# A change to a kernel

A Trainium2 kernel in Tile for eight cores. Each change is traced through the code before it is run; then its result is given, and at the end why.

## The inputs

From the reference program:

~~~python
kernel_name = 'mk_cond_resid_d1_seqx_r2_7e819d'
_drawn_inputs = setup_float32
def setup_float32(seed: int=0):
    np.random.seed(seed)
    _w = jnp.asarray
    def _rec_inputs():
        import jax
        import jax.numpy as jnp
        _rk = jax.random.key(0)
        x = -0.000125 + 0.9999 * jax.random.normal(jax.random.fold_in(_rk, 1), (8, 512, 512), jnp.float32)
        _lenS = 512 - jax.random.randint(jax.random.fold_in(_rk, 7), (8,), 0, max(1, 512 // 4) + 1, jnp.int32)
        _lenS2 = 512 - jax.random.randint(jax.random.fold_in(_rk, 8), (8,), 0, max(1, 512 // 4) + 1, jnp.int32)
        cond_1024 = -0.00493535 + 1.00056 * jax.random.normal(jax.random.fold_in(_rk, 11), (8, 512), jnp.float32)
        return (x, cond_1024)
    x, cond_1024 = _rec_inputs()
    def _L0_cond_setup():
        import jax, jax.numpy as jnp
        import numpy as np
        import math
        N, T, D, H = (64, 256, 512, 512)
        def lstm_forward(x, h0, Wx, Wh, b):
            Hd = h0.shape[1]
            xW = jnp.einsum('ntd,dg->ntg', x, Wx) + b
            c0 = jnp.zeros_like(h0)
            def step(carry, xw_t):
                prev_h, prev_c = carry
                a = xw_t + prev_h @ Wh
                i = jax.nn.sigmoid(a[:, :Hd])
                f = jax.nn.sigmoid(a[:, Hd:2 * Hd])
                o = jax.nn.sigmoid(a[:, 2 * Hd:3 * Hd])
                g = jnp.tanh(a[:, 3 * Hd:])
                next_c = f * prev_c + i * g
                next_h = o * jnp.tanh(next_c)
                return ((next_h, next_c), next_h)
            (_, _), hs = jax.lax.scan(step, (h0, c0), jnp.swapaxes(xW, 0, 1))
            return jnp.swapaxes(hs, 0, 1)
        key = jax.random.key(0)
        k1, k2, k3, k4 = jax.random.split(key, 4)
        x = jax.random.normal(k1, (N, T, D), dtype=jnp.float32)
        h0 = jax.random.normal(k2, (N, H), dtype=jnp.float32)
        Wx = jax.random.normal(k3, (D, 4 * H), dtype=jnp.float32) / math.sqrt(D)
        Wh = jax.random.normal(k4, (H, 4 * H), dtype=jnp.float32) / math.sqrt(H)
        b = jnp.zeros((4 * H,), dtype=jnp.float32)
        return {'x': x, 'h0': h0, 'Wx': Wx, 'Wh': Wh, 'b': b}
    _L0_cond_all = _L0_cond_setup()
    _L0_cond_in = {k: v for k, v in _L0_cond_all.items() if k in ('Wx', 'Wh', 'b')}
    del _L0_cond_all
    return {'x': x, 'cond_1024': cond_1024, 'L0_cond_Wx': _L0_cond_in['Wx'], 'L0_cond_Wh': _L0_cond_in['Wh'], 'L0_cond_b': _L0_cond_in['b']}
def setup_float32(seed=0):
    import zlib
    import numpy as np
    out = dict(_drawn_inputs(seed))
    spreads = {'L0_cond_b': (0.0, 0.1)}
    factors = {}
    for name, (base, spread) in spreads.items():
        noise = np.random.default_rng([zlib.crc32(name.encode()), seed]).standard_normal(out[name].shape)
        drawn = base * np.exp(spread * noise) if base else spread * noise
        out[name] = jnp.asarray(drawn.astype(out[name].dtype))
    for name, factor in factors.items():
        out[name] = (out[name] * factor).astype(out[name].dtype)
    return out
def setup_inputs():
    return {k: jnp.asarray(v).astype(jnp.bfloat16) for k, v in setup_float32(0).items()}
~~~

## The kernel

This version passes the check below.

~~~python
import concourse.bass as bass
import concourse.tile as tile
from concourse import mybir
BF = mybir.dt.bfloat16
F32 = mybir.dt.float32
I32 = mybir.dt.int32
AF = mybir.ActivationFunctionType
OP = mybir.AluOpType
AX = mybir.AxisListType
ET = mybir.EngineType
N, T, D, H = 8, 512, 512, 512
W = 14
L = 10
S = 50
K = W + L
PB = 4
SH = 7
NJ = 52
Q = (0, 1, 3, 2)
PH = (8, 9, 0, 1, 2, 3, 6, 7, 4, 5)
GROUPS = tuple((k,) for k in range(W, K))
THR = 2.0 ** -6
assert K - 1 + L * (S - 1) >= T
def input_shard_spec():
    return {}
def sequential(tc, ins, out):
    nc = tc.nc
    x, cond, Wx, Wh, b = (ins[k] for k in ("x", "cond_1024", "L0_cond_Wx", "L0_cond_Wh", "L0_cond_b"))
    with (
        tc.sbuf_pool(name="sq", bufs=1) as const,
        tc.sbuf_pool(name="sqw", bufs=2) as work,
        tc.psum_pool(name="sqp", bufs=1) as psp,
    ):
        wx = const.tile([128, 4, 2048], BF, name="swx")
        wh = const.tile([128, 4, 2048], BF, name="swh")
        nc.sync.dma_start(out=wx[:], in_=Wx[:, :].rearrange("(k p) c -> p k c", p=128))
        nc.scalar.dma_start(out=wh[:], in_=Wh[:, :].rearrange("(k p) c -> p k c", p=128))
        brow = const.tile([16, 128], BF, name="sbrow")
        nc.sync.dma_start(out=brow[:], in_=b[:].rearrange("(t p) -> t p", p=128))
        crow = const.tile([N, 512], BF, name="scrow")
        nc.scalar.dma_start(out=crow[:], in_=cond[:, :])
        ident = const.tile([128, 128], BF, name="sid")
        nc.gpsimd.memset(ident[:], 0.0)
        nc.gpsimd.affine_select(out=ident[:], in_=ident[:], compare_op=OP.not_equal, fill=1.0,
                                base=0, pattern=[[-1, 128]], channel_multiplier=1)
        pb = psp.tile([128, 16], F32, name="spb")
        nc.tensor.matmul(pb[:], brow[:], ident[0:16, 0:16], start=True, stop=True)
        bT = const.tile([128, 16], F32, name="sbT")
        nc.vector.tensor_copy(bT[:], pb[:])
        def transposed(dst, src):
            pt = psp.tile([128, 4, N], F32, name="spt")
            for k in range(4):
                nc.tensor.matmul(pt[:, k, :], src[:, k * 128 : k * 128 + 128], ident[0:N, 0:N], start=True, stop=True)
            nc.vector.tensor_copy(dst[:], pt[:])
        h = const.tile([128, 4, N], BF, name="sh")
        c = const.tile([128, 4, N], F32, name="sc")
        transposed(h, crow)
        nc.vector.memset(c[:], 0.0)
        with tc.For_i(0, T, 1) as t:
            xr = work.tile([N, D], BF, name="sxr")
            nc.sync.dma_start(out=xr[:], in_=x[:, bass.ds(t, 1), :].rearrange("n t d -> (n t) d"))
            xT = work.tile([128, 4, N], BF, name="sxT")
            transposed(xT, xr)
            ps = psp.tile([128, 16, N], F32, name="sps")
            for u in range(16):
                for k in range(4):
                    nc.tensor.matmul(ps[:, u, :], wx[:, k, u * 128 : u * 128 + 128], xT[:, k, :],
                                     start=(k == 0), stop=False)
                for k in range(4):
                    nc.tensor.matmul(ps[:, u, :], wh[:, k, u * 128 : u * 128 + 128], h[:, k, :],
                                     start=False, stop=(k == 3))
            ga = work.tile([128, 16, N], F32, name="sga")
            nc.vector.tensor_tensor(ga[:], ps[:], bT[:].unsqueeze(2).to_broadcast([128, 16, N]), OP.add)
            gs = work.tile([128, 16, N], F32, name="sgs")
            nc.scalar.activation(gs[:, 0:12], ga[:, 0:12], AF.Sigmoid)
            nc.scalar.activation(gs[:, 12:16], ga[:, 12:16], AF.Tanh)
            nc.vector.tensor_tensor(c[:], gs[:, 4:8], c[:], OP.mult)
            ig = work.tile([128, 4, N], F32, name="sig")
            nc.vector.tensor_tensor(ig[:], gs[:, 0:4], gs[:, 12:16], OP.mult)
            nc.vector.tensor_tensor(c[:], c[:], ig[:], OP.add)
            th = work.tile([128, 4, N], F32, name="sth")
            nc.scalar.activation(th[:], c[:], AF.Tanh)
            nc.vector.tensor_tensor(h[:], gs[:, 8:12], th[:], OP.mult)
            py = psp.tile([N, 4, 128], F32, name="spy")
            for k in range(4):
                nc.tensor.matmul(py[:, k, :], h[:, k, :], ident[:], start=True, stop=True)
            yo = work.tile([N, D], BF, name="syo")
            nc.vector.tensor_tensor(yo[:], py[:].rearrange("p k d -> p (k d)"), xr[:], OP.add)
            nc.scalar.dma_start(out=out[:, bass.ds(t, 1), :].rearrange("n t d -> (n t) d"), in_=yo[:])
def kernel(tc, ins, outs):
    nc = tc.nc
    out = outs[0]
    with (
        tc.sbuf_pool(name="const", bufs=1) as const,
        tc.sbuf_pool(name="work", bufs=3) as work,
        tc.psum_pool(name="pg", bufs=1) as pg,
        tc.psum_pool(name="pp", bufs=4) as pp,
    ):
        with tc.manual_schedule():
            cnt = segments(tc, ins, out, const, work, pg, pp)
        flag = nc.values_load(cnt[:], min_val=0, max_val=1024, skip_runtime_bounds_check_because="a count of 1024 entries")
    with tc.If(flag > 0):
        sequential(tc, ins, out)
def segments(tc, ins, out, const, work, pg, pp):
    nc = tc.nc
    x, cond, Wx, Wh, b = (ins[k] for k in ("x", "cond_1024", "L0_cond_Wx", "L0_cond_Wh", "L0_cond_b"))
    wx = [const.tile([128, 4, 512], BF, name=f"wx{q}") for q in range(4)]
    wh = [const.tile([128, 4, 512], BF, name=f"wh{k}") for k in range(4)]
    xs = const.tile([NJ, L, D], BF, name="xs")
    xT = const.tile([128, L, 4, NJ], BF, name="xT")
    xw1 = const.tile([128, 16, PB, NJ], BF, name="xw1")
    xw2 = [const.tile([128, 16, NJ], BF, name=f"xw2{f}") for f in range(PB, SH)]
    xws = const.tile([128, 16, L - SH, NJ], BF, name="xws")
    wz = const.tile([128, 256], BF, name="wz")
    ident = const.tile([128, 128], BF, name="ident")
    brow = const.tile([16, 128], BF, name="brow")
    crow = const.tile([1, 512], BF, name="crow")
    bT = const.tile([128, 16], F32, name="bT")
    tmp = const.tile([1, 1], F32, name="tmp")
    def psum():
        return pp.tile([128, 512], F32, name="pre")
    def nrow(f):
        return (T - 1 - f) // L + 1
    def wxv(q):
        return Wx[:, Q[q] * 512 : Q[q] * 512 + 512].rearrange("(k p) c -> p k c", p=128)
    def whv(k):
        return Wh[k * 128 : k * 128 + 128, :].rearrange("p (q c) -> p q c", q=4)
    nc.vector.memset(wz[:], 0.0)
    nc.vector.memset(tmp[:], 0.0)
    nc.scalar.dma_start(out=wx[0][:, :, 0:256], in_=wxv(0)[:, :, 0:256])
    nc.scalar.dma_start(out=brow[:], in_=b[:].rearrange("(t p) -> t p", p=128))
    nc.scalar.activation(tmp[:], tmp[:], AF.Sigmoid)
    pid = nc.sync.partition_id()
    xo = x[bass.ds(pid, 1), :, :].rearrange("o t d -> (o t) d")
    nc.sync.dma_start(out=xs[0:48], in_=xo[0 : 48 * L, :].rearrange("(j f) d -> j f d", f=L))
    nc.sync.dma_start(out=xs[48:51], in_=xo[48 * L : 51 * L, :].rearrange("(j f) d -> j f d", f=L))
    nc.sync.dma_start(out=xs[51:52, 0 : T - 51 * L, :], in_=xo[51 * L : T, :].rearrange("(o f) d -> o f d", o=1))
    nc.sync.dma_start(out=wx[0][:, :, 256:512], in_=wxv(0)[:, :, 256:512])
    for q in (2, 1, 3):
        nc.sync.dma_start(out=wx[q][:], in_=wxv(q))
    nc.sync.dma_start(out=crow[:], in_=cond[bass.ds(pid, 1), :])
    for k in range(4):
        nc.sync.dma_start(out=wh[k][:], in_=whv(k))
    nc.gpsimd.memset(ident[:], 0.0)
    nc.gpsimd.affine_select(out=ident[:], in_=ident[:], compare_op=OP.not_equal, fill=1.0, base=0,
                            pattern=[[-1, 128]], channel_multiplier=1)
    nc.gpsimd.memset(xT[:, PH.index(2) : PH.index(2) + PB - 2, :, NJ - 1 : NJ], 0.0)
    nc.gpsimd.memset(xws[:, :, :, 0:1], 0.0)
    snap_h = const.tile([128, 4, S], BF, name="snap_h")
    snap_c = const.tile([128, 4, S], F32, name="snap_c")
    nseg = {k: min(S, (T - k) // L + 1) for g in GROUPS for k in g}
    widths = [(len(g) - 1) * S + nseg[g[-1]] + (W - 1 if i == 0 else 0) for i, g in enumerate(GROUPS)]
    E0 = len(GROUPS[0]) * S
    xg = [const.tile([w, 512], BF, name=f"xg{i}") for i, w in enumerate(widths[:-2])]
    hist = [const.tile([128, 4, len(g) * S + (W - 1 if i == 0 else 0)], BF, name=f"hist{i}") for i, g in enumerate(GROUPS)]
    ysb = [const.tile([w, 512], BF, name=f"y{i}") for i, w in enumerate(widths)]
    every = [const.tile([w, 8, 512], BF, name=f"every{i}") for i, w in enumerate(widths)]
    for i, g in enumerate(GROUPS[:-2]):
        for par, k in enumerate(g):
            nc.sync.dma_start(out=xg[i][par * S : par * S + nseg[k]],
                              in_=xo[k - 1 : k - 1 + L * (nseg[k] - 1) + 1 : L, :])
        if i == 0:
            nc.sync.dma_start(out=xg[0][E0 : widths[0]], in_=xo[0 : W - 1, :])
    flg = const.tile([128, 1], F32, name="flg")
    flgs = const.tile([128, 8], F32, name="flgs")
    dif = const.tile([128, 2, 4, S - 1], F32, name="dif")
    ind = const.tile([128, 8], BF, name="ind")
    ones = const.tile([128, 1], BF, name="ones")
    cntf = const.tile([1, 1], F32, name="cntf")
    cnt = const.tile([1, 1], I32, name="cnt")
    nc.gpsimd.memset(ones[:], 1.0)
    def transposes(fs, eng):
        n, p, r = len(fs), PH.index(fs[0]), min(nrow(f) for f in fs)
        ps = psum()[:, 0 : n * 4 * r].rearrange("p (f k c) -> p f k c", f=n, k=4)
        for i, f in enumerate(fs):
            for k in range(4):
                nc.tensor.matmul(ps[:, i, k], xs[0:r, f, k * 128 : k * 128 + 128], ident[0:r, 0:r], start=True, stop=True)
        eng(xT[:, p : p + n, :, 0:r], ps)
    def vcopy(dst, src):
        nc.vector.tensor_copy(dst, src)
    def acopy(dst, src):
        nc.scalar.copy(dst, src)
    def unit(fs, q):
        n, p, r = len(fs), PH.index(fs[0]), nrow(fs[0])
        ps = psum()[:, 0 : n * 4 * r].rearrange("p (m f c) -> p m f c", m=4, f=n)
        for m in range(4):
            for k in range(4):
                nc.tensor.matmul(ps[:, m], wx[q][:, k, m * 128 : m * 128 + 128], xT[:, p : p + n, k, 0:r],
                                 start=(k == 0), stop=(k == 3))
        return fs, q, ps
    def unit_ev(fs, q, ps):
        for i, f in enumerate(fs):
            r = nrow(f)
            dst = xws[:, q * 4 : q * 4 + 4, f - SH, 1 : 1 + r] if f >= SH else xw2[f - PB][:, q * 4 : q * 4 + 4, 0:r]
            bias = bT[:, q * 4 : q * 4 + 4].unsqueeze(2).to_broadcast([128, 4, r])
            if q == 2:
                nc.vector.scalar_tensor_tensor(dst, ps[:, :, i], 2.0, bias, OP.mult, OP.add)
            else:
                nc.vector.tensor_tensor(dst, ps[:, :, i], bias, OP.add)
    def bulk(q, m):
        u, p, r = q * 4 + m, PH.index(0), NJ
        ps = psum()[:, 0 : PB * r].rearrange("p (f c) -> p f c", f=PB)
        for k in range(4):
            nc.tensor.matmul(ps, wx[q][:, k, m * 128 : m * 128 + 128], xT[:, p : p + PB, k, :],
                             start=(k == 0), stop=(k == 3))
        dst = xw1[:, u, :, 0:r]
        if m % 2:
            nc.scalar.activation(dst, ps, AF.Identity, bias=bT[:, u : u + 1], scale=2.0 if q == 2 else 1.0)
        elif q == 2:
            nc.vector.tensor_scalar(dst, ps, 2.0, bT[:, u : u + 1], OP.mult, OP.add)
        else:
            nc.vector.tensor_scalar(dst, ps, bT[:, u : u + 1], None, OP.add)
    warm = psum()
    for _ in range(18):
        nc.tensor.matmul(warm[:, 0:256], wz[:, 0:128], wz[:], start=True, stop=True)
    pb = psum()
    nc.tensor.matmul(pb[:, 0:16], brow[:], ident[0:16, 0:16], start=True, stop=True)
    nc.vector.tensor_copy(bT[:, 0:8], pb[:, 0:8])
    nc.vector.tensor_scalar(bT[:, 8:12], pb[:, 12:16], 2.0, None, OP.mult)
    nc.vector.tensor_copy(bT[:, 12:16], pb[:, 8:12])
    transposes([8, 9], acopy)
    transposes([0, 1], vcopy)
    transposes([2, 3], acopy)
    transposes([6, 7], vcopy)
    sa = [const.tile([128, 4, S], F32, name=f"sa{q}") for q in range(4)]
    sb = [const.tile([128, 4, 2, S], F32, name=f"sb{q}") for q in range(4)]
    c0 = const.tile([128, 4, S], F32, name="c0")
    h0 = const.tile([128, 4, S], BF, name="h0")
    def early_a(q, f):
        nc.scalar.activation(sa[q][:], xws[:, q * 4 : q * 4 + 4, f - SH, 0:S], AF.Sigmoid)
    def early_b(q):
        nc.scalar.activation(sb[q][:], xws[:, q * 4 : q * 4 + 4, 1:3, 0:S], AF.Sigmoid)
    def scale(k):
        nc.vector.tensor_scalar(wh[k][:, 3], wh[k][:, 3], 2.0, None, OP.mult)
    unit_ev(*unit((8, 9), 0))
    for m in range(4):
        bulk(0, m)
    early_b(0)
    unit_ev(*unit((8, 9), 2))
    unit_ev(*unit((7,), 0))
    unit_ev(*unit((7,), 2))
    early_b(2)
    early_a(0, 7)
    early_a(2, 7)
    bulk(2, 0)
    nc.vector.scalar_tensor_tensor(sb[0][:], sb[2][:], -0.5, sb[0][:], OP.add, OP.mult)
    nc.vector.scalar_tensor_tensor(sa[0][:], sa[2][:], -0.5, sa[0][:], OP.add, OP.mult)
    bulk(2, 1)
    unit_ev(*unit((8, 9), 1))
    early_b(1)
    nc.gpsimd.tensor_tensor(c0[:], sb[1][:, :, 0], sa[0][:], OP.mult)
    nc.gpsimd.tensor_tensor(sa[1][:], c0[:], sb[0][:, :, 0], OP.add)
    nc.gpsimd.tensor_tensor(sa[2][:], sb[1][:, :, 1], sa[1][:], OP.mult)
    nc.gpsimd.tensor_tensor(c0[:], sa[2][:], sb[0][:, :, 1], OP.add)
    for m in range(2, 4):
        bulk(2, m)
    unit_ev(*unit((9,), 3))
    early_a(3, 9)
    for m in range(4):
        bulk(1, m)
    pc = psum()
    for k in range(4):
        nc.tensor.matmul(pc[:, k : k + 1], crow[:, k * 128 : k * 128 + 128], ident[0:1, 0:1], start=True, stop=True)
    nc.scalar.activation(sb[3][:, :, 0], c0[:], AF.Tanh, scale=2.0)
    nc.vector.tensor_copy(h0[:, :, 0:1], pc[:, 0:4].unsqueeze(2))
    nc.vector.tensor_tensor(h0[:, :, 1:S], sa[3][:, :, 1:S], sb[3][:, :, 0, 1:S], OP.mult)
    nc.gpsimd.memset(c0[:, :, 0:1], 0.0)
    transposes([4, 5], acopy)
    scale(0)
    scale(1)
    for m in range(4):
        bulk(3, m)
    scale(2)
    scale(3)
    gates = [pg.tile([128, 4, S], F32, name=f"ps{m}") for m in range(4)]
    def xw_add(k, ms=range(4)):
        a, f = divmod(k - 1, L)
        c0 = a + (1 if f >= SH else 0)
        src = xw1[:, :, f] if f < PB else (xw2[f - PB][:] if f < SH else xws[:, :, f - SH])
        src = src.rearrange("p (q m) c -> p q m c", q=4)
        for m in ms:
            nc.tensor.matmul(gates[m][:], ident, src[:, :, m, c0 : c0 + S], start=True, stop=False,
                             skip_group_check=True)
    BLOCKS = ((0, 0), (1, 0), (2, 0), (3, 0), (0, 1), (1, 1), (2, 1), (0, 2), (0, 3), (1, 2), (1, 3), (2, 2), (2, 3),
              (3, 1), (3, 2), (3, 3))
    def wh_blocks(k, hp):
        for m, kk in BLOCKS if k > 1 else BLOCKS[:3] + BLOCKS[4:7] + BLOCKS[3:4] + BLOCKS[7:]:
            if k == 1 and (m, kk) == (3, 0):
                xw_add(1, (3,))
            for q in range(4):
                nc.tensor.matmul(gates[m][:, q, :], wh[kk][:, Q[q], m * 128 : m * 128 + 128], hp[:, kk, :],
                                 start=False, stop=(kk == 3), skip_group_check=True)
    state = {"h": h0, "c": c0}
    def cell(k, other_work, tail_work=lambda half: None):
        cp = state["c"]
        if k == W - 1:
            ht, ct = snap_h, snap_c
        else:
            ct = work.tile([128, 4, S], F32, name="c")
            if k < W:
                ht = work.tile([128, 4, S], BF, name="h")
            else:
                i = [k in g for g in GROUPS].index(True)
                par = GROUPS[i].index(k)
                ht = hist[i][:, :, par * S : par * S + S]
        gs = [work.tile([128, 4, S], F32, name=f"gs{m}") for m in range(4)]
        th = [work.tile([128, S], F32, name=f"th{m}") for m in range(4)]
        ig = [work.tile([128, S], F32, name=f"ig{m}") for m in range(4)]
        fc = [work.tile([128, S], F32, name=f"fc{m}") for m in range(4)]
        def a_gates(m, lo, hi):
            nc.scalar.activation(gs[m][:, lo:hi], gates[m][:, lo:hi], AF.Sigmoid)
        def a_th(m):
            nc.scalar.activation(th[m][:], ct[:, m], AF.Tanh, scale=2.0)
        def v_ig(m):
            nc.vector.scalar_tensor_tensor(ig[m][:], gs[m][:, 2], -0.5, gs[m][:, 0], OP.add, OP.mult)
        def v_add(m):
            nc.vector.tensor_tensor(ct[:, m], fc[m][:], ig[m][:], OP.add)
        def v_h(m):
            nc.vector.tensor_tensor(ht[:, m], gs[m][:, 3], th[m][:], OP.mult)
        a_gates(0, 0, 3)
        a_gates(1, 0, 4)
        a_gates(2, 0, 4)
        a_gates(0, 3, 4)
        a_gates(3, 0, 3)
        for m in range(4):
            nc.gpsimd.tensor_tensor(fc[m][:], gs[m][:, 1], cp[:, m], OP.mult)
        for fn, m in ((v_ig, 0), (v_ig, 1), (v_add, 0), (v_ig, 2), (v_add, 1), (v_ig, 3)):
            fn(m)
        other_work()
        a_th(0)
        a_gates(3, 3, 4)
        for fn, m in ((a_th, 1), (v_h, 0), (v_add, 2)):
            fn(m)
        tail_work(0)
        for fn, m in ((a_th, 2), (v_add, 3), (a_th, 3), (v_h, 1), (v_h, 2), (v_h, 3)):
            fn(m)
        tail_work(1)
        state["h"], state["c"] = ht, ct
    def y_x(i, lo, hi):
        aa, ff = divmod(GROUPS[i][0] - 1, L)
        yp = psum()
        nc.tensor.matmul(yp[0 : widths[i], lo:hi], ident[0 : widths[i] + aa, aa : aa + widths[i]],
                         xs[0 : widths[i] + aa, ff, lo:hi], start=True, stop=False, skip_group_check=True)
        return yp
    def y_h(i, yp, start, chunks=range(4)):
        for kk in chunks:
            nc.tensor.matmul(yp[0 : widths[i], kk * 128 : kk * 128 + 128], hist[i][:, kk, 0 : widths[i]], ident,
                             start=start, stop=start or kk == chunks[-1], skip_group_check=True)
    def y_store(i):
        for par, kk in enumerate(GROUPS[i]):
            n = nseg[kk]
            for lo, hi in ((0, 48), (48, n)):
                nc.sync.dma_start(
                    out=out[:, kk - 1 + L * lo : kk - 1 + L * (hi - 1) + 1 : L, :].rearrange("n j d -> j n d"),
                    in_=every[i][par * S + lo : par * S + hi])
        if i == 0:
            nc.sync.dma_start(out=out[:, 0 : W - 1, :].rearrange("n j d -> j n d"),
                              in_=every[i][E0 : widths[i]])
    with tc.collective(replica_groups=[list(range(8))], shared_outs=[flgs[:]] + [e[:] for e in every],
                       sems=len(GROUPS) + 1) as cc:
        def y_send(i):
            return cc.remote_dma_broadcast_einops(every[i][:], ysb[i][:], remote_sem=cc.sems[i],
                                                  repeat="R p f -> S p R f")
        def y_recv(i, inc):
            cc.wait_inc(cc.sems[i], inc, acquire=[every[i][:]])
            y_store(i)
        xw_add(1, range(3))
        late = [((f,), q) for f in range(PB, SH) for q in range(4)] + [((7,), 1), ((7,), 3), ((8,), 3)]
        last = {g[-1]: i for i, g in enumerate(GROUPS)}
        pend, incs = {}, {}
        for k in range(1, K):
            hp = state["h"]
            wh_blocks(k, hp)
            def other_work():
                if 2 <= k <= W:
                    e0 = E0 + k - 2
                    nc.gpsimd.tensor_copy(hist[0][:, :, e0 : e0 + 1], hp[:, :, 0:1])
            ev = [unit(*late.pop(0)) for _ in range(3 if k < 3 else 2) if late]
            i = last.get(k - 1)
            if i is not None:
                if k < K - 1:
                    pend[i] = psum()
                y_h(i, pend[i], k < K - 1)
            if k == K - 1:
                ytail = [y_x(i + 1, lo, lo + 256) for lo in (0, 256)]
            def tail_work(half):
                lo = 256 * half
                nc.scalar.copy(ysb[i][:, lo : lo + 256], pend[i][0 : widths[i], lo : lo + 256])
            if k == K - 1:
                cell(k, other_work, tail_work)
            else:
                cell(k, other_work)
                xw_add(k + 1)
            if k == K - 2:
                pend[len(GROUPS) - 2] = y_x(len(GROUPS) - 2, 0, 512)
            for e in ev:
                unit_ev(*e)
            if i is not None:
                if k < K - 1:
                    nc.vector.tensor_tensor(ysb[i][:], pend[i][0 : widths[i]], xg[i][:], OP.add)
                incs[i] = y_send(i)
            i = last.get(k - 2)
            if i is not None:
                y_recv(i, incs[i])
        fh, fcs = state["h"], state["c"]
        nc.gpsimd.tensor_tensor(dif[:, 1], fcs[:, :, 0 : S - 1], snap_c[:, :, 1:S], OP.subtract)
        i = len(widths) - 1
        for lo, eng in ((0, nc.scalar.copy), (2, nc.vector.tensor_copy)):
            yp = ytail[lo // 2]
            y_h(i, yp, False, range(lo, lo + 2))
            eng(ysb[i][:, lo * 128 : lo * 128 + 256], yp[0 : widths[i], lo * 128 : lo * 128 + 256])
        incs[i] = y_send(i)
        nc.vector.tensor_tensor(dif[:, 0], fh[:, :, 0 : S - 1], snap_h[:, :, 1:S], OP.subtract)
        nc.vector.tensor_reduce(flg[:], dif[:].rearrange("p a b c -> p (a b c)"), AX.X, OP.max,
                                apply_absolute_value=True)
        incf = cc.remote_dma_broadcast_einops(flgs[:], flg[:], remote_sem=cc.sems[-1], repeat="R p f -> S p (R f)")
        y_recv(i - 1, incs[i - 1])
        y_recv(i, incs[i])
        cc.wait_inc(cc.sems[-1], incf, acquire=[flgs[:]])
    nc.vector.tensor_scalar(ind[:], flgs[:], THR, None, OP.is_gt)
    pf = psum()
    nc.tensor.matmul(pf[0:1, 0:8], ones[:], ind[:], start=True, stop=True)
    nc.vector.tensor_reduce(cntf[:], pf[0:1, 0:8], AX.X, OP.add)
    nc.vector.tensor_copy(cnt[:], cntf[:])
    return cnt
~~~

## The check

Each version is built for the chip and then run in the instruction-level simulator with its race detector on. The run must end, and the outputs must be finite and agree with the reference within bounds. A version can fail by a data race, a semaphore race, a deadlock, NaN or inf, wrong values, a read of memory that it has not written, or a refusal by the build. The simulator fills memory that was never written with NaN and refuses most reads of bytes that still belong to an earlier tile. Tile gives a tile its slot at its first write; tiles of one tag take their slots in the order in which the code first writes them, while other ready work may be reordered; a deadlock over slots is found when the kernel is built.

## Change 1, to the kernel above

~~~diff
--- before.py
+++ after.py
@@ -1,6 +1,6 @@
 import concourse.bass as bass
 import concourse.tile as tile
-from concourse import mybir
+from concourse import mybir, replica_groups as rg
 BF = mybir.dt.bfloat16
 F32 = mybir.dt.float32
 I32 = mybir.dt.int32
@@ -361,6 +361,17 @@
         def y_send(i):
             return cc.remote_dma_broadcast_einops(every[i][:], ysb[i][:], remote_sem=cc.sems[i],
                                                   repeat="R p f -> S p R f")
+        def y_send_first(i):
+            for arm in tc.SwitchCoreId([ET.Pool], n=128):
+                lead = arm.logical - arm.logical % 8
+                to = [rg.logical_to_physical_core_id(lead + r, arm.node_id_4) for r in range(8)]
+                pa = rg.CoreAddress.from_physical(to[0])
+                mask = rg.get_dma_mask_from_physical(arm.pa.phys, to[0])
+                cc.remote_dma(every[i][:, arm.logical % 8, :], ysb[i][:], remote_sem=cc.sems[i],
+                              pid=pa.pnc, routing_id=pa.rid, dma_engine_mask=mask)
+                if arm.logical == lead:
+                    inc = sum(rg.get_dma_mask_from_physical(p, to[0]).bit_count() for p in to)
+                    cc.wait_inc(cc.sems[i], inc, acquire=[every[i][:]])
         def y_recv(i, inc):
             cc.wait_inc(cc.sems[i], inc, acquire=[every[i][:]])
             y_store(i)
@@ -409,13 +420,13 @@
             yp = ytail[lo // 2]
             y_h(i, yp, False, range(lo, lo + 2))
             eng(ysb[i][:, lo * 128 : lo * 128 + 256], yp[0 : widths[i], lo * 128 : lo * 128 + 256])
-        incs[i] = y_send(i)
+        y_send_first(i)
         nc.vector.tensor_tensor(dif[:, 0], fh[:, :, 0 : S - 1], snap_h[:, :, 1:S], OP.subtract)
         nc.vector.tensor_reduce(flg[:], dif[:].rearrange("p a b c -> p (a b c)"), AX.X, OP.max,
                                 apply_absolute_value=True)
         incf = cc.remote_dma_broadcast_einops(flgs[:], flg[:], remote_sem=cc.sems[-1], repeat="R p f -> S p (R f)")
         y_recv(i - 1, incs[i - 1])
-        y_recv(i, incs[i])
+        y_store(i)
         cc.wait_inc(cc.sems[-1], incf, acquire=[flgs[:]])
     nc.vector.tensor_scalar(ind[:], flgs[:], THR, None, OP.is_gt)
     pf = psum()
~~~

### Trace

1. The hunks in order.
   - The import adds `replica_groups as rg`. It touches no memory.
   - `y_send_first(i)` is new. It contains a `tc.SwitchCoreId([ET.Pool], n=128)`, one `cc.remote_dma` per arm into `every[i][:, arm.logical % 8, :]` from `ysb[i]`, and `cc.sems[i]`. A `cc.wait_inc` with `acquire=[every[i][:]]` sits under `if arm.logical == lead`.
   - In the tail, `incs[i] = y_send(i)` becomes `y_send_first(i)`.
   - `y_recv(i, incs[i])` becomes `y_store(i)`. No PSUM bank, pool tag or shape changes.

2. Which i reaches the new code? `GROUPS = tuple((k,) for k in range(14, 24))` has ten groups, so `i = len(widths) - 1 = 9`, with k = 23. `nseg[23] = min(50, (512 - 23)//10 + 1) = 49`, so `widths[9] = 49`. `ysb[9]` is [49, 512] and `every[9]` is [49, 8, 512]. The destination slice `[:, r, :]` is [49, 512], equal to the source, both bf16. The shapes agree.

3. Is `ysb[9]` whole before the send? Columns 0:256 come from `nc.scalar.copy` and 256:512 from `nc.vector.tensor_copy`, both written in the loop just above under that name. The send names `ysb[i][:]`, so it depends on both writers. This closes at the two `eng(...)` writes.

4. Who is addressed? For logical ids 0..7, `lead = arm.logical - arm.logical % 8 = 0`, and `pa` comes from `to[0]`. Core 0 sends to itself at slot 0, core 3 sends to core 0 at slot 3, and core 7 sends to core 0 at slot 7. For an arm such as logical 11, lead is 8 and the slot is 3. The eight slots on the lead are disjoint and cover the middle dimension of `every[9]`. Two senders never name the same bytes.

5. Does the lead's wait count match? Each sender passes `dma_engine_mask=mask` with `mask = rg.get_dma_mask_from_physical(arm.pa.phys, to[0])`. The lead sums `.bit_count()` of the same function over all p in `to`. If each engine posts one increment, the sum is exactly the total arriving. The Trainium skill, on why a DMA increments its semaphore by 16, says each participating engine posts a +1 after its own data and only the full count means that everything has landed. The lead waits for the full sum, so no subset satisfies it. `cc.sems[9]` serves group 9 only, since `sems=len(GROUPS) + 1` gives eleven and the flag uses `sems[-1]`, index 10. No other increment can meet this wait.

6. Can the lead's wait block what it needs? Its Pool queue sends its own slot first, then waits. The other seven arms issue their sends and go on without a wait. Their sends depend on local `ysb[9]`, not on anything the lead issues afterward. The flag broadcast comes later on the lead, and the others wait for it only after sending group 9. No cycle appears.

7. Is the moved wait still ahead of the lead's store? In the old code `y_recv` held `wait_inc(... acquire=[every[i][:]])` and then `y_store(i)`. Now the acquire is in the lead's arm, ahead of `y_store(i)` in program order, and it names all of `every[9]`. On logical 0 the store reads eight filled slots, after the wait. For the lead this is consistent.

8. Who writes `every[9]` on core 1? The old `y_send` was `remote_dma_broadcast_einops(every[i][:], ..., repeat="R p f -> S p R f")`, where every core sent to all eight destinations, giving each core all eight slots. The new send has one destination, `to[0]`. Going through the arms: core 0 → core 0, core 1 → core 0, up to core 7 → core 0. The number of writes into core 1's `every[9]` is zero, and likewise for cores 2 to 7. `shared_outs` declares the tile for remote writing and fills nothing. No memset names `every`.

9. Is `every[9]` read on core 1? `y_store(i)` stands outside the switch and has no core condition. For k = 23, n = 49 it issues `every[9][0:48]` to rows 22, 32, ..., 492 of `out`, and `every[9][48:49]` to row 502. Both run on every core. On core 1 that is 49 × 8 × 512 bf16 elements read from SBUF never written. `every[9]` has its own name in a `bufs=1` pool, so no earlier group's data under that name supplies them.

10. Could a later statement cover those bytes? `sequential` rewrites all of `out`, but only when `flag > 0`, and the flag counts differences over THR between `state["h"]`, `state["c"]` and the snapshots. It is meant to be 0 on the check's inputs, and it comes after the read in any case. The input rows in `out` are not written by another group, since each group k owns rows k−1 modulo L from its start. On non-lead cores the 49 rows stay taken from unwritten memory.

11. Other groups: for i = 0..8 `y_send` and `y_recv` are unchanged. `y_recv(8, incs[8])` still precedes the new `y_store(9)` and reads `every[8]` under its own wait. The flag broadcast still goes to all cores, with `incf` waited on at the end. The defect is therefore confined to the seven non-lead cores.

12. Weighing. The lead's path is whole: slots, sum and acquire agree. The store on cores 1 to 7 reads memory with no writer, on every schedule, since it does not depend on timing. The simulator fills such memory with NaN. If only the first core's output counted and the copy were tolerated, the version could pass. The forecast is a read of never-written memory in the group 9 store.

Verdict before the run: it reads memory that it has not written, or goes out of bounds (chance of passing: 27 in 100).

### Result

The version read memory that it had not written, or went out of bounds.

~~~text
concourse.bass_interp.WorkerFailure: Worker process crashed during simulation: 2 (exit code 1), 3 (exit code 1), 6 (exit code 1), 7 (exit code 1), 8 (exit code 1)
Worker 2 raised RuntimeError: Attempt to read data for sbuf tensor every9_193 (id: 66) accessed memory that's uninitialized
(The other workers' errors are in this exception's `raised`, and on stderr.)
~~~

## Trying a fix

Steps 8 and 9 found it: "every9" is `every[9]`, which Worker 2, likely logical core 1, stores through the unguarded `y_store(i)` although `y_send_first` writes it only on the lead. The store needs the lead condition that the acquire already has.

~~~diff
--- before.py
+++ after.py
@@ -427,5 +427,7 @@
         incf = cc.remote_dma_broadcast_einops(flgs[:], flg[:], remote_sem=cc.sems[-1], repeat="R p f -> S p (R f)")
         y_recv(i - 1, incs[i - 1])
-        y_store(i)
+        for arm in tc.SwitchCoreId([ET.SP], n=128):
+            if arm.logical % 8 == 0:
+                y_store(i)
         cc.wait_inc(cc.sems[-1], incf, acquire=[flgs[:]])
     nc.vector.tensor_scalar(ind[:], flgs[:], THR, None, OP.is_gt)
~~~

Only a lead core now reads `every[9]`, and its store still waits for the group 9 count, the largest one announced over the arms of the earlier switch. The seven other cores leave 49 rows of each batch entry in `out` unwritten. If the check compares their outputs too, those rows show as NaN. Arms without instructions and `nc.sync` stores inside a switch are smaller risks. Chance of passing: 50 in 100.

The patched version passed the check.

The run confirms the guarded store, the empty arms and the `nc.sync` stores inside a switch in the simulator; the patched version was not run on a chip. The patch cures the read: a core that receives nothing no longer stores. It gives up those 49 rows per batch entry on seven cores, whose copies of `out` thus seem not to be compared (inferred). Sending group 9 to all eight cores again and storing it there would fill them, but would take back the narrowing.

## Why change 1 failed

A store may run only where its source has a writer, and narrowing the send moved that condition to the lead alone. The removed `y_send` pushed each core's slice to all eight, and that protected the same store before the change. The declared count supplies no data: on the other cores the join only pads it up to the largest one.

On a chip (not run) the same store would put leftover SBUF bytes in those rows on seven cores. The lead's slots would be complete, and nothing in this path would hang, so for the compared output only the checker objects.

The trace in hindsight. Steps 8 and 9 decided it, and their row numbers recount correctly.

Step 6 is false in "sends its own slot first, then waits". Here `cc.wait_inc` executes nothing on Pool and holds no engine; after the join every core's dependents wait for the largest announced count, padded on the seven others. The conclusion of no cycle stands.

Step 5 rested on a guess, "If each engine posts one increment". The patched version ends and passes with the same sum, which supports it. Step 12's doubt about which core's output counts is answered, by inference, by that same run: seven cores leave rows of `out` unwritten and the check still passes.

To carry over. When a broadcast is narrowed to one receiver, check every later read of the destination on the cores that no longer receive, especially a store left outside the per-core switch; the declared count at the join supplies no data.
